# A change to a kernel

A Trainium2 kernel in Tile for eight cores. Each change is traced through the code before it is run; then its result is given, and at the end why.

## The inputs

From the reference program:

~~~python
kernel_name = 'mk_early_fusion_d1_tok_img1024_r4_38bcdd'
~~~

The reference program's inputs, by name, type and shape, before any split over the cores:

~~~text
x: bfloat16 [64, 3, 84, 84]
txt: bfloat16 [64, 77, 256]
L0_tok_W: bfloat16 [768, 256]
L0_attn_Wq: bfloat16 [256, 256]
L0_attn_Wk: bfloat16 [256, 256]
L0_attn_Wv: bfloat16 [256, 256]
L0_attn_gq: bfloat16 [16]
L0_attn_gk: bfloat16 [16]
L0_attn_Wo: bfloat16 [256, 256]
L0_attn_bo: bfloat16 [256]
L0_attn_ln_w: bfloat16 [256]
L0_attn_ln_b: bfloat16 [256]
L0_ffn_Wg: bfloat16 [256, 8]
L0_ffn_W1: bfloat16 [8, 256, 1024]
L0_ffn_b1: bfloat16 [8, 1024]
L0_ffn_W2: bfloat16 [8, 1024, 256]
L0_ffn_b2: bfloat16 [8, 256]
~~~

## The kernel

This version passes the check below.

~~~python
import concourse.bass as bass
import concourse.tile as tile
from concourse import mybir
BF = mybir.dt.bfloat16
F16 = mybir.dt.float16
F32 = mybir.dt.float32
I32 = mybir.dt.int32
U32 = mybir.dt.uint32
ALU = mybir.AluOpType
ACT = mybir.ActivationFunctionType
AX = mybir.AxisListType
NB, T, NI, NT, D = 8, 102, 25, 77, 256
E, F, CAP = 8, 1024, 3264
GROUPS = [(0, 2), (2, 5), (5, 8)]
EPS = 1e-5
THRESH, SHARP = 0.29514, 15.0
SL = 128
Q = 4
def input_shard_spec():
    m = ("core_a", "core_b", "hbm")
    return {"x": (m, None, None, None), "txt": (m, None, None)}
def kernel(tc, ins, outs):
    nc = tc.nc
    V, S, G, PE, SP = nc.vector, nc.scalar, nc.gpsimd, nc.tensor, nc.sync
    x, txt, out = ins["x"], ins["txt"], outs[0]
    PSUM = bass.MemoryType.PSUM
    from contextlib import ExitStack
    es = ExitStack()
    with es:
        cp = es.enter_context(tc.tile_pool(name="const", bufs=1))
        wk = es.enter_context(tc.tile_pool(name="work", bufs=2))
        psp = es.enter_context(tc.tile_pool(name="psp", bufs=4, space=PSUM))
        BANKS = {"ps": 4, "av": 2, "yp": 1, "lg": 1}
        def ps(name, shape=(128, 512), dt=F32, tag="ps"):
            return psp.tile(list(shape), dt, name=name, tag=tag, bufs=BANKS[tag])
        def after(later, earlier):
            tc.add_manual_dep(later.ins, earlier.ins.name,
                              mybir.DependencyInfo(mybir.DependencyClass.NoSync, mybir.DependencyReason.DATA),
                              reason="accumulation groups share a bank")
        def behind(later, earlier, why):
            tc.add_manual_dep(later.ins, earlier.ins.name,
                              mybir.DependencyInfo(mybir.DependencyClass.Sync, mybir.DependencyReason.DATA), reason=why)
        early = ExitStack()
        pre_p = early.enter_context(tc.tile_pool(name="early", bufs=1))
        xs = pre_p.tile([96, 5, 4, 84], BF, name="xs")
        xq = x[:, :, 0:80, :].rearrange("b c (pi j r) w -> j (b c) pi (r w)", pi=5, j=4)
        for j in range(4):
            (SP if j % 2 == 0 else S).dma_start(out=xs[24 * j:24 * j + 24].rearrange("p pi r w -> p pi (r w)"), in_=xq[j])
        Ht = pre_p.tile([NT, NB, D], BF, name="Ht")
        SP.dma_start(out=Ht[:], in_=txt[:, :, :].rearrange("b t d -> t b d"))
        wraw = {}
        for n in ("Wq", "Wk", "Wv", "Wo"):
            wraw[n] = cp.tile([128, 2, D], BF, name="r" + n)
        sv = cp.tile([128, 128], BF, name="sv")
        V.memset(sv[:], 0.0)
        SP.dma_start(out=sv[0:2, :], in_=ins["L0_attn_ln_w"][:].rearrange("(k p) -> k p", p=128))
        SP.dma_start(out=sv[2:4, :], in_=ins["L0_attn_ln_b"][:].rearrange("(k p) -> k p", p=128))
        ones = cp.tile([128, 128], BF, name="ones")
        G.memset(ones[:], 1.0)
        half = cp.tile([128, 8], F32, name="half")
        V.memset(half[:], -0.5)
        warm = cp.tile([1, 1], F32, name="warm")
        S.activation(warm[:], half[0:1, 0:1], ACT.Gelu)
        ident = cp.tile([128, 128], BF, name="ident")
        G.affine_select(out=ident[:], in_=ones[:], pattern=[[-1, 128]], compare_op=ALU.is_equal, fill=0.0,
                        base=0, channel_multiplier=1)
        for n in ("Wq", "Wk"):
            G.dma_start(out=wraw[n][:], in_=ins["L0_attn_" + n][:, :].rearrange("(k p) d -> p k d", p=128))
        tw = pre_p.tile([128, 6, D], BF, name="tw")
        G.dma_start(out=tw[:], in_=ins["L0_tok_W"][:, :].rearrange("(k p) d -> p k d", p=128))
        H = cp.tile([128, NB, D], F32, name="H")
        bo = cp.tile([128, D], BF, name="bo")
        wg = cp.tile([128, 2, E], BF, name="wg")
        b2 = cp.tile([128, E, D], BF, name="b2")
        W1 = cp.tile([128, E, 2, F], BF, name="W1")
        W2 = cp.tile([128, E, 8, D], BF, name="W2")
        b1r = cp.tile([128, E, 2, 128], BF, name="b1r")
        xp = pre_p.tile([96, 4, 400], BF, name="xp")
        scr = nc.dram_tensor("patch_scr", [600, 256], BF)
        for r in range(4):
            (S.copy if r % 2 == 0 else V.tensor_copy)(
                xp[:, r, :].rearrange("p (pw pi pj) -> p pw pi pj", pi=5, pj=5),
                xs[:, :, r, 0:80].rearrange("p pi (pj pw) -> p pw pi pj", pj=5))
        xst = SP.dma_start(out=scr[:, :].rearrange("r i -> (r i)").rearrange("(q j e) -> j q e", j=4, e=1600),
                           in_=xp[:].rearrange("p r e -> p (r e)"))
        un = pre_p.tile([128, 5, 256], BF, name="un")
        und = SP.dma_start(out=un[:120, :, :], in_=scr[:, :].rearrange("(a p) i -> p a i", p=120))
        upper = cp.tile([128, 128], BF, name="upper")
        hsel = cp.tile([128, 8], BF, name="hsel")
        htmp = cp.tile([128, 8], BF, name="htmp")
        G.affine_select(out=htmp[:], in_=ones[:, :8], pattern=[[-16, 8]], compare_op=ALU.is_ge, fill=0.0,
                        base=0, channel_multiplier=1)
        G.affine_select(out=hsel[:], in_=htmp[:], pattern=[[16, 8]], compare_op=ALU.is_ge, fill=0.0,
                        base=15, channel_multiplier=-1)
        hall = pre_p.tile([32, 4, 128], BF, name="hall")
        hall2 = pre_p.tile([32, 4, 128], BF, name="hall2")
        on4 = ones[:32, :].unsqueeze(1).broadcast_to([32, 4, 128])
        G.affine_select(out=hall[:], in_=on4, pattern=[[128, 4], [1, 128]], compare_op=ALU.is_ge, fill=0.0,
                        base=0, channel_multiplier=-16)
        G.affine_select(out=hall2[:], in_=hall[:], pattern=[[-128, 4], [-1, 128]], compare_op=ALU.is_ge, fill=0.0,
                        base=15, channel_multiplier=16)
        pk = pre_p.tile([32, 2, 16], F32, name="pk")
        G.affine_select(out=pk[:], in_=ones[:32, :32].rearrange("p (j k) -> p j k", j=2), pattern=[[-1, 2], [-2, 16]],
                        compare_op=ALU.is_equal, fill=0.0, base=0, channel_multiplier=1)
        vps = ps("vps", (128, 1024), BF)
        PE.transpose(vps[:, :4], sv[:4, :], ident[:4, :4])
        vT = cp.tile([128, 4], F32, name="vT")
        S.copy(vT[:], vps[:, :4])
        lnb = cp.tile([128, 2], BF, name="lnb")
        S.copy(lnb[:], vps[:, 2:4])
        wqk = cp.tile([128, 2, 2, D], BF, name="wqk")
        for i, n in enumerate(("Wq", "Wk")):
            for k in range(2):
                S.activation(wqk[:, k, i, :], wraw[n][:, k, :], ACT.Copy, scale=vT[:, k:k + 1])
        bps = ps("bps")
        for i, n in enumerate(("Wq", "Wk")):
            for m in range(2):
                for k in range(2):
                    mi = PE.matmul(bps[:, 2 * i + m:2 * i + m + 1], lhsT=wraw[n][:, k, 128 * m:128 * m + 128],
                                   rhs=lnb[:, k:k + 1], start=k == 0, stop=k == 1)
                    if i + m > 0 and k == 0:
                        after(mi, last)
                    last = mi
        bqk = cp.tile([128, 4], F32, name="bqk")
        S.copy(bqk[:], bps[:, :4])
        gv2 = cp.tile([2, 128], BF, name="gv2")
        G.dma_start(out=gv2[0:1, :], in_=ins["L0_attn_gq"][:].unsqueeze(0).unsqueeze(0).broadcast_to([1, 8, 16]))
        G.dma_start(out=gv2[1:2, :], in_=ins["L0_attn_gk"][:].unsqueeze(0).unsqueeze(0).broadcast_to([1, 8, 16]))
        cb = cp.tile([128, 1], F32, name="cb")
        G.memset(cb[:], -0.5 * SHARP * THRESH)
        G.affine_select(out=upper[:], in_=ones[:], pattern=[[1, 128]], compare_op=ALU.is_gt, fill=0.0,
                        base=0, channel_multiplier=-1)
        iof = cp.tile([128, 128], F32, name="iof")
        G.iota(iof[:], pattern=[[1, 128]], base=0, channel_multiplier=0, allow_small_or_imprecise_dtypes=True)
        ioe = cp.tile([128, E], F32, name="ioe")
        G.iota(ioe[:], pattern=[[SL, E]], base=0, channel_multiplier=0, allow_small_or_imprecise_dtypes=True)
        io16 = cp.tile([128, 128], F16, name="io16")
        G.tensor_scalar(io16[:], iof[:], -1000.0, 1.0, op0=ALU.add, op1=ALU.mult)
        onf = pre_p.tile([128, T], F32, name="onf")
        G.memset(onf[:], 1.0)
        shf = pre_p.tile([128, T], F32, name="shf")
        G.affine_select(out=shf[:], in_=onf[:], pattern=[[-1, T]], compare_op=ALU.is_equal, fill=0.0,
                        base=NI, channel_multiplier=1)
        shi = pre_p.tile([128, 4, NI], F32, name="shi")
        G.affine_select(out=shi[:], in_=onf[:, :NI].unsqueeze(1).broadcast_to([128, 4, NI]), pattern=[[-32, 4], [-1, NI]],
                        compare_op=ALU.is_equal, fill=0.0, base=0, channel_multiplier=1)
        trif = cp.tile([128, 8, 8], F32, name="trif")
        G.affine_select(out=trif[:], in_=onf[:, :64].rearrange("p (a b) -> p a b", a=8), pattern=[[1, 8], [-1, 8]],
                        compare_op=ALU.is_gt, fill=0.0, base=0, channel_multiplier=0)
        bsel = cp.tile([128, 4, SL], BF, name="bsel")
        G.affine_select(out=bsel[:], in_=ones[:].unsqueeze(1).broadcast_to([128, 4, SL]), pattern=[[-1, 4], [0, SL]],
                        compare_op=ALU.is_equal, fill=0.0, base=0, channel_multiplier=1)
        row0 = cp.tile([128, 128], BF, name="row0")
        G.affine_select(out=row0[:], in_=ones[:], pattern=[[0, 128]], compare_op=ALU.is_equal, fill=0.0,
                        base=0, channel_multiplier=1)
        RW = 3 * T + 128
        ress = [cp.tile([128, RW], F16, name=f"res{j}") for j in range(8)]
        for t_ in ress:
            G.memset(t_[:, 4 * T:], 0.0)
        for b_ in (b2, b1r):
            G.memset(b_[:], 0.0)
        for n in ("Wv", "Wo"):
            S.dma_start(out=wraw[n][:], in_=ins["L0_attn_" + n][:, :].rearrange("(k p) d -> p k d", p=128))
        hl = G.dma_start(out=H[NI:T, :, :], in_=txt[:, :, :].rearrange("b t d -> t b d"))
        rest = [hl,
                SP.dma_start(out=bo[:], in_=ins["L0_attn_bo"][:].unsqueeze(0).broadcast_to([128, D])),
                SP.dma_start(out=wg[:], in_=ins["L0_ffn_Wg"][:, :].rearrange("(k p) e -> p k e", p=128)),
                SP.dma_start(out=b2[0:1], in_=ins["L0_ffn_b2"][:, :].unsqueeze(0)),
                SP.dma_start(out=b1r[0:4], in_=ins["L0_ffn_b1"][:, :].rearrange("e (a f p) -> f e a p", a=2, p=128))]
        for w_ in rest:
            behind(w_, xst, "loads needed later queue behind the patches")
        for e in range(E):
            for w_ in (SP.dma_start(out=W1[:, e, :, :], in_=ins["L0_ffn_W1"][e].rearrange("(k p) f -> p k f", p=128)),
                       SP.dma_start(out=W2[:, e, :, :], in_=ins["L0_ffn_W2"][e].rearrange("(f p) d -> p f d", p=128))):
                behind(w_, und, "expert weights load behind the patches")
        def rsqrt(xv, rows, n, tag):
            y = wk.tile([128, n], F32, name="rs_y", tag=tag + "y")
            t = wk.tile([128, n], F32, name="rs_t", tag=tag + "t")
            ti = wk.tile([128, n], I32, name="rs_i", tag=tag + "i")
            r = slice(0, rows)
            V.tensor_scalar(ti[r], xv.bitcast(I32), 1, None, op0=ALU.logical_shift_right)
            V.tensor_scalar(y[r].bitcast(I32), ti[r], -1, 0x5F3759DF, op0=ALU.mult, op1=ALU.add)
            for _ in range(2):
                V.tensor_tensor(t[r], y[r], y[r], op=ALU.mult)
                V.scalar_tensor_tensor(t[r], t[r], -0.5, xv, op0=ALU.mult, op1=ALU.mult)
                V.scalar_tensor_tensor(y[r], t[r], 1.5, y[r], op0=ALU.add, op1=ALU.mult)
            return y
        def lnln(mv, rows, nb, tag, eng=V):
            ab = wk.tile([128, 2, nb], F32, name="ab", tag=tag + "ab")
            r = slice(0, rows)
            V.tensor_scalar(ab[r, 0, :], mv[r, :, 1], EPS, None, op0=ALU.add)
            V.tensor_scalar(ab[r, 1, :], mv[r, :, 1], 1.0 + EPS, EPS * EPS, op0=ALU.mult, op1=ALU.add)
            if eng is G:
                y = wk.tile([128, 2 * nb], F32, name="rs", tag=tag + "rs")
                G.tensor_tensor(y[r], ab[r].rearrange("p a b -> p (a b)"), half[r, :2 * nb], op=ALU.pow)
            else:
                y = rsqrt(ab[r].rearrange("p a b -> p (a b)"), rows, 2 * nb, tag)
            sc = wk.tile([128, nb], F32, name="sc", tag=tag + "sc")
            V.scalar_tensor_tensor(sc[r], ab[r, 1, :], 0.5, y[r, 0:nb], op0=ALU.mult, op1=ALU.mult)
            V.tensor_tensor(sc[r], sc[r], y[r, nb:2 * nb], op=ALU.mult)
            return y, sc
        x1T = cp.tile([128, 2, NB, T], BF, name="x1T")
        qp = cp.tile([128, 2, 2, NB, T], BF, name="qp")
        kk = cp.tile([128, 2, NB, T], BF, name="kk")
        def qkproj(w, cols, nb, half, t0, rawt, sqt, tag):
            for c in range(4):
                i, m = c // 2, c % 2
                pt = ps("qk")
                for k in range(2):
                    PE.matmul(pt[:, :cols], lhsT=wqk[:, k, i, 128 * m:128 * m + 128], rhs=x1T[:, k, half:half + nb, t0:t0 + w],
                              start=k == 0, stop=k == 1)
                S.activation(rawt[:, c, :], pt[:, :cols], ACT.Identity, bias=bqk[:, c:c + 1])
                V.tensor_tensor(sqt[:, c, :], rawt[:, c, :], rawt[:, c, :], op=ALU.mult)
        def invnorm(ss, rows, n, tag):
            y = pre_p.tile([128, n], F32, name="in_y", tag=tag + "y")
            t = pre_p.tile([128, n], F32, name="in_t", tag=tag + "t")
            ti = pre_p.tile([128, n], I32, name="in_i", tag=tag + "i")
            rn = pre_p.tile([128, n], BF, name="rn", tag=tag + "rn")
            r = slice(0, rows)
            V.tensor_scalar(ti[r], ss.bitcast(I32), 1, None, op0=ALU.logical_shift_right)
            V.tensor_scalar(y[r].bitcast(I32), ti[r], -1, 0x5F1FFFF9, op0=ALU.mult, op1=ALU.add)
            V.tensor_tensor(t[r], y[r], ss, op=ALU.mult)
            V.tensor_tensor(t[r], t[r], y[r], op=ALU.mult)
            V.scalar_tensor_tensor(t[r], t[r], -2.38924456, y[r], op0=ALU.add, op1=ALU.mult)
            V.tensor_scalar(rn[r], t[r], -0.703952253, 1e12, op0=ALU.mult, op1=ALU.min)
            return rn
        rawt, rnt, ssts, scts = [], [], [], []
        stt_ = wk.tile([128, NB, 6], F32, name="stt_", tag="stt_")
        mvt = wk.tile([128, NB, 2], F32, name="mvt", tag="mvt")
        sct_ = cp.tile([128, NB], F32, name="sct_")
        def text_ln(q):
            for b in range(Q * q, Q * q + Q):
                V.bn_stats(stt_[:NT, b, :], Ht[:, b, :])
            for b in range(Q * q, Q * q + Q):
                V.bn_aggr(mvt[:NT, b, :], stt_[:NT, b, :])
            rt, sc = lnln(mvt[:, Q * q:Q * q + Q, :], NT, Q, f"lt{q}", V if q == 0 else G)
            V.tensor_copy(sct_[:NT, Q * q:Q * q + Q], sc[:NT, :])
            tp = ps("x1p", (128, 2, Q, 128), BF)
            for bb in range(Q):
                b = Q * q + bb
                x1 = wk.tile([128, D], BF, name="x1", tag="x1", bufs=4)
                V.tensor_scalar(x1[:NT], Ht[:, b, :], mvt[:NT, b, 0:1], rt[:NT, Q + bb:Q + bb + 1], op0=ALU.subtract, op1=ALU.mult)
                for m in range(2):
                    PE.transpose(tp[:, m, bb, :NT], x1[:NT, 128 * m:128 * m + 128], ident[:NT, :NT])
            for m in range(2):
                (S.copy if m == 0 else V.tensor_copy)(x1T[:, m, Q * q:Q * q + Q, NI:T], tp[:, m, :, :NT])
        def text_qk(q):
            raw = pre_p.tile([128, 4, Q * NT], BF, name=f"raw{q}")
            sq = pre_p.tile([128, 4, Q * NT], BF, name="sq", tag=f"sq{q}")
            rawt.append(raw)
            qkproj(NT, Q * NT, Q, Q * q, NI, raw, sq, f"t{q}")
            sst = ps("sst", tag="lg" if q == 0 else "yp")
            for bb in range(Q):
                for c in range(4):
                    o0 = 32 * bb + 8 * c
                    PE.matmul(sst[:NT, o0:o0 + 8], lhsT=sq[:, c, NT * bb:NT * bb + NT], rhs=hsel[:], start=True, stop=True)
            rnt.append(invnorm(sst[:NT, :128], NT, 128, f"it{q}"))
        def text_norm(q):
            tp = ps("rnp", (128, Q, 256), BF)[:32]
            for bb in range(Q):
                PE.transpose(tp[:, bb, :NT], rnt[q][:NT, 32 * bb:32 * bb + 32], ident[:NT, :NT])
            rnT = wk.tile([32, Q, NT], BF, name="rnT", tag="rnT")
            S.copy(rnT[:], tp[:, :, :NT])
            for v in range(6):
                c = v // 2 if v < 4 else v - 2
                rb = ps("rb")
                PE.matmul(rb[:, :Q * NT], lhsT=hrow[:, v, :], rhs=rnT[:].rearrange("h b t -> h (b t)"), start=True, stop=True)
                o = (qp[:, v // 2, v % 2, :, :] if v < 4 else kk[:, v - 4, :, :])[:, Q * q:Q * q + Q, NI:T]
                if v >= 4:
                    rs_ = wk.tile([128, Q * NT], BF, name="rs_", tag="rs_")
                    S.copy(rs_[:], rb[:, :Q * NT])
                    rb = rs_
                (V if v < 4 else G).tensor_tensor(o, rb[:, :Q * NT].rearrange("p (b t) -> p b t", b=Q),
                                rawt[q][:, c, :].rearrange("p (b t) -> p b t", b=Q), op=ALU.mult)
        text_ln(0)
        text_qk(0)
        par = pre_p.tile([32, 2], F32, name="par")
        V.reduce_sum(par[:], pk[:], axis=AX.X)
        hrow = cp.tile([32, 6, 128], BF, name="hrow")
        for v in range(6):
            if v < 4:
                V.tensor_scalar(hrow[:, v, :], hall2[:, v // 2, :], par[:, v % 2:v % 2 + 1], None, op0=ALU.mult)
            else:
                V.tensor_copy(hrow[:, v, :], hall2[:, v - 2, :])
        gps = ps("gps", (128, 1024), BF)
        PE.transpose(gps[:, :2], gv2[:, :], ident[:2, :2])
        gT = cp.tile([128, 2], F32, name="gT")
        V.tensor_copy(gT[:], gps[:, :2])
        gsel = cp.tile([128, 2, 2, 32], BF, name="gsel")
        V.memset(gsel[:], 0.0)
        for i in range(2):
            for m in range(2):
                V.tensor_scalar(gsel[:, i, m, 16 * i + 8 * m:16 * i + 8 * m + 8], hsel[:], gT[:, i:i + 1], None, op0=ALU.mult)
        unT = pre_p.tile([128, 2, NB, 96], BF, name="unT")
        V.memset(unT[:, :, :, 75:96], 0.0)
        for hf in range(2):
            tp = ps("ups", (128, 1024), BF)
            for a in range(5):
                PE.transpose(tp[:, 120 * a:120 * a + 120], un[:120, a, 128 * hf:128 * hf + 128], ident[:120, :120])
            (V.tensor_copy if hf == 0 else S.copy)(unT[:, hf, :, :75], tp[:, :600].rearrange("p (b u) -> p b u", b=NB))
        sti = wk.tile([128, 2, 6], F32, name="sti", tag="sti")
        mvi = wk.tile([128, 2, 2], F32, name="mvi", tag="mvi")
        emb = []
        for q in range(2):
            ep_ = ps("emb", tag="av")
            emb.append(ep_)
            n = 0
            for j in range(3):
                for hf in range(2):
                    for bb in range(Q):
                        PE.matmul(ep_[32 * bb:32 * bb + 32, :D], lhsT=unT[:, hf, Q * q + bb, j:96:3], rhs=tw[:, 2 * j + hf, :],
                                  start=n == 0, stop=n == 5)
                    n += 1
            V.bn_stats(sti[:, q, :], ep_[:, :D])
            V.bn_aggr(mvi[:, q, :], sti[:, q, :])
        ri, sci = lnln(mvi, 128, 2, "li", G)
        for q in range(2):
            x1 = wk.tile([128, D], BF, name="x1i", tag="x1i")
            V.tensor_scalar(x1[:], emb[q][:, :D], mvi[:, q, 0:1], ri[:, 2 + q:3 + q], op0=ALU.subtract, op1=ALU.mult)
            tp = ps("x1ip", (128, 1024), BF, tag="lg" if q == 0 else "yp")
            for m in range(2):
                PE.transpose(tp[:, 128 * m:128 * m + 128], x1[:, 128 * m:128 * m + 128], ident[:])
            (V.tensor_copy if q == 0 else S.copy)(
                x1T[:, :, Q * q:Q * q + Q, 0:NI], tp[:, :256].rearrange("p (m b t) -> p m b t", m=2, b=Q)[:, :, :, :NI])
        text_norm(0)
        rawi = pre_p.tile([128, 4, NB * NI], BF, name="rawi")
        sqi = pre_p.tile([128, 4, NB * NI], BF, name="sqi")
        qkproj(NI, NB * NI, NB, 0, 0, rawi, sqi, "i")
        ssi = ps("ssi", tag="lg")
        for q in range(2):
            for c in range(4):
                PE.matmul(ssi[:100, 32 * q + 8 * c:32 * q + 8 * c + 8], lhsT=sqi[:, c, 100 * q:100 * q + 100], rhs=hsel[:],
                          start=True, stop=True)
        rni = invnorm(ssi[:100, :64], 100, 64, "ii")
        tp = ps("rnpi", (128, 1024), BF, tag="yp")
        for q in range(2):
            PE.transpose(tp[:32, 100 * q:100 * q + 100], rni[:100, 32 * q:32 * q + 32], ident[:100, :100])
        rnTi = wk.tile([32, 200], BF, name="rnTi", tag="rnTi")
        S.copy(rnTi[:], tp[:32, :200])
        for v in (0, 1, 4, 2, 3, 5):
            c = v // 2 if v < 4 else v - 2
            rb = ps("rbi")
            PE.matmul(rb[:, :NB * NI], lhsT=hrow[:, v, :], rhs=rnTi[:], start=True, stop=True)
            o = (qp[:, v // 2, v % 2, :, :] if v < 4 else kk[:, v - 4, :, :])[:, :, 0:NI]
            V.tensor_tensor(o, rb[:, :NB * NI].rearrange("p (b t) -> p b t", b=NB),
                            rawi[:, c, :].rearrange("p (b t) -> p b t", b=NB), op=ALU.mult)
        sc2 = cp.tile([128, NB, 2], F32, name="sc2")
        G.memset(sc2[:, :, 0], 1.0)
        def v_scale(q):
            sps = ps("sps", tag="yp")
            PE.matmul(sps[:T, 0:Q], lhsT=shf[:NT, :], rhs=sct_[:NT, Q * q:Q * q + Q], start=True, stop=False, skip_group_check=True)
            for bb in range(Q):
                PE.matmul(sps[:NI, bb:bb + 1], lhsT=shi[:, bb, :], rhs=sci[:, q:q + 1],
                          start=False, stop=bb == Q - 1, skip_group_check=True)
            V.tensor_copy(sc2[:T, Q * q:Q * q + Q, 1], sps[:T, :Q])
        v_scale(0)
        for q in range(2):
            for bb in range(Q):
                (V.tensor_copy if bb % 2 == 0 else S.copy)(H[0:NI, Q * q + bb, :], emb[q][32 * bb:32 * bb + NI, :D])
        for b in range(NB):
            G.tensor_tensor(H[:T, b, :], H[:T, b, :], bo[:T, :], op=ALU.add)
        GR = [{"gi": gi, "b0": b0, "nb": b1 - b0} for gi, (b0, b1) in enumerate(GROUPS)]
        state = {}
        cnt = cp.tile([128, 17], F32, name="cnt")
        V.memset(cnt[:], 0.0)
        top = cp.tile([1, 8], F32, name="top")
        V.memset(top[:], 0.0)
        mv2 = cp.tile([128, NB, 2], F32, name="mv2")
        def stage2(b):
            gt = wk.tile([128, 2, 16], F32, name="gt", tag="gt", bufs=3)
            gv = wk.tile([128, D], BF, name="gv", tag="gv", bufs=3)
            vp = ps("vp")
            for k in range(2):
                last = PE.matmul(vp[:T, :D], lhsT=x1T[:, k, b, :], rhs=wraw["Wv"][:, k, :], start=k == 0, stop=k == 1)
            n = 0
            for v in range(6):
                i, m = (0, v // 2) if v < 4 else (1, v - 4)
                mi = PE.matmul(vp[:T, 256:288], lhsT=qp[:, m, v % 2, b, :] if i == 0 else kk[:, m, b, :], rhs=gsel[:, i, m, :],
                               start=v == 0, stop=v == 5)
                if v == 0:
                    after(mi, last)
            V.tensor_tensor(gt[:T], vp[:T, 256:288].rearrange("p (a h) -> p a h", a=2),
                            sc2[:T, b, :].unsqueeze(2).broadcast_to([T, 2, 16]), op=ALU.mult)
            V.tensor_tensor(gv[:T].rearrange("p (h d) -> p h d", d=16), vp[:T, :D].rearrange("p (h d) -> p h d", d=16),
                            gt[:T, 1, :].unsqueeze(2).broadcast_to([T, 16, 16]), op=ALU.mult)
            yield
            for j in range(4):
                sp = ps("sp")
                for m in range(2):
                    PE.matmul(sp[:T, 2 * T * m:2 * T * m + 2 * T], lhsT=kk[32 * j:32 * j + 32, m, b, :],
                              rhs=qp[32 * j:32 * j + 32, m, :, b, :], start=True, stop=True)
                res = ress[4 * (b % 2) + j]
                S.activation(res[:T, :4 * T], sp[:T, :4 * T], ACT.Tanh, bias=cb[:T, 0:1], scale=0.5 * SHARP)
                if j % 2 == 1:
                    yield
            av = ps("av", tag="av")
            PE.matmul(av[:, :D], lhsT=ones[:T, :], rhs=gv[:T, :], start=True, stop=False, skip_group_check=True)
            for j in range(4):
                res = ress[4 * (b % 2) + j]
                for s4 in range(4):
                    h = 8 * (s4 // 2) + 2 * j + s4 % 2
                    mi = PE.matmul(av[:, 16 * h:16 * h + 16], lhsT=res[:T, T * s4:T * s4 + 128], rhs=gv[:T, 16 * h:16 * h + 16],
                                   start=False, stop=(j == 3 and s4 == 3), skip_group_check=True)
            coll = wk.tile([128, D], BF, name="coll", tag="coll")
            V.tensor_tensor(coll[:T].rearrange("p (h d) -> p h d", d=16), av[:T, :D].rearrange("p (h d) -> p h d", d=16),
                            gt[:T, 0, :].unsqueeze(2).broadcast_to([T, 16, 16]), op=ALU.mult)
            yield
            tp = ps("cp", (128, 1024), BF)
            for m in range(2):
                PE.transpose(tp[:, 128 * m:128 * m + T], coll[:T, 128 * m:128 * m + 128], ident[:T, :T])
            cT = wk.tile([128, 2, T], BF, name="cT", tag="cT")
            V.tensor_copy(cT[:], tp[:, :256].rearrange("p (m t) -> p m t", m=2)[:, :, :T])
            yield
            for k in range(2):
                PE.matmul(av[:T, 256:512], lhsT=cT[:, k, :], rhs=wraw["Wo"][:, k, :], start=k == 0, stop=k == 1)
            V.tensor_tensor(H[:T, b, :], H[:T, b, :], av[:T, 256:512], op=ALU.add)
            st2 = wk.tile([128, 6], F32, name="st2", tag="st2")
            V.bn_stats(st2[:T, :], H[:T, b, :])
            V.bn_aggr(mv2[:T, b, :], st2[:T, :])
        acc = cp.tile([128, 24], BF, name="acc")
        V.memset(acc[:], 0.0)
        for gd in GR:
            gd["x2"] = cp.tile([128, gd["nb"], D], BF, name=f"x2_{gd['gi']}")
            G.memset(gd["x2"][96:128], 0.0)
            gd["pm"] = cp.tile([128, gd["nb"], 8], F32, name=f"pm_{gd['gi']}")
            G.memset(gd["pm"][96:128], 0.0)
            gd["n"] = cp.tile([1, 12], I32, name=f"n32_{gd['gi']}")
            for j, c_ in enumerate((1, SL, 4, 2)):
                G.memset(gd["n"][:, 8 + j:9 + j], c_)
        def stage3(gd):
            gi, b0, nb, x2, pm, n32 = (gd[n] for n in ("gi", "b0", "nb", "x2", "pm", "n"))
            a2 = wk.tile([128, nb], F32, name="a2", tag="a2")
            V.tensor_scalar(a2[:T], mv2[:T, b0:b0 + nb, 1], EPS, None, op0=ALU.add)
            r2 = wk.tile([128, nb], F32, name="r2", tag="r2")
            G.tensor_tensor(r2[:T], a2[:T], half[:T, :nb], op=ALU.pow)
            nm = wk.tile([128, nb], F32, name="nm", tag="nm")
            V.scalar_tensor_tensor(nm[:T], mv2[:T, b0:b0 + nb, 0], -1.0, r2[:T], op0=ALU.mult, op1=ALU.mult)
            lgp = ps("lgp", tag="lg")
            x2T = wk.tile([128, nb, 2, T], BF, name="x2T", tag="x2T", bufs=1)
            for i in range(nb):
                if i % 2 == 0:
                    S.activation(x2[:T, i, :], H[:T, b0 + i, :], ACT.Identity, bias=nm[:T, i:i + 1], scale=r2[:T, i:i + 1])
                else:
                    V.tensor_scalar(x2[:T, i, :], H[:T, b0 + i, :], mv2[:T, b0 + i, 0:1], r2[:T, i:i + 1],
                                    op0=ALU.subtract, op1=ALU.mult)
            yield
            tp = ps("x2p", (128, nb, 2, 128), BF)
            for i in range(nb):
                for m in range(2):
                    PE.transpose(tp[:, i, m, :T], x2[:T, i, 128 * m:128 * m + 128], ident[:T, :T])
            V.tensor_copy(x2T[:], tp[:, :, :, :T])
            yield
            last = None
            for i in range(nb):
                for k in range(2):
                    mi = PE.matmul(lgp[:T, 8 * i:8 * i + 8], lhsT=x2T[:, i, k, :], rhs=wg[:, k, :], start=k == 0, stop=k == 1)
                    if last is not None and k == 0:
                        after(mi, last)
                    last = mi
            lg = wk.tile([128, nb, 8], F32, name="lg", tag="lg")
            S.copy(lg[:T].rearrange("p b e -> p (b e)"), lgp[:T, :8 * nb])
            mx = wk.tile([128, nb, 8], F32, name="mx", tag="mx")
            ix = wk.tile([128, nb, 8], U32, name="ix", tag="ix")
            for i in range(nb):
                V.max(mx[:T, i, :], lgp[:T, 8 * i:8 * i + 8])
            for i in range(nb):
                V.max_index(ix[:T, i, :], mx[:T, i, :], lg[:T, i, :])
            mk = cp.tile([128, nb, 24], BF, name=f"mk_{gi}")
            gd["mk"] = mk
            V.tensor_tensor(mk[:T, :, 0:16].rearrange("p b (k e) -> p b k e", k=2),
                            iof[:T, 0:8].unsqueeze(1).unsqueeze(1).broadcast_to([T, nb, 2, 8]),
                            ix[:T, :, 0:2].unsqueeze(3).broadcast_to([T, nb, 2, 8]), op=ALU.is_equal)
            V.tensor_tensor(mk[:T, :, 16:24], mk[:T, :, 0:8], mk[:T, :, 8:16], op=ALU.add)
            yield
            pp = lgp[:T, 32:32 + 24 * nb].rearrange("p (b e) -> p b e", e=24)
            mi = PE.matmul(pp, lhsT=upper[:T, :T], rhs=mk[:T], start=True, stop=False, skip_group_check=True)
            after(mi, last)
            for sh in range(1, nb):
                PE.matmul(pp[:, sh:nb, :], lhsT=ones[:T, :T], rhs=mk[:T, 0:nb - sh, :], start=False, stop=False, skip_group_check=True)
            last = PE.matmul(pp, lhsT=ones[:T, :T], rhs=acc[:T, :].unsqueeze(1).broadcast_to([T, nb, 24]),
                             start=False, stop=True, skip_group_check=True)
            for i in range(nb):
                mi = PE.matmul(lgp[0:1, 128:136], lhsT=ones[:T, 0:1], rhs=mk[:T, i, 16:24], start=i == 0, stop=i == nb - 1)
                if i == 0:
                    after(mi, last)
            V.tensor_scalar(n32[:, 0:8], lgp[0:1, 128:136], 1.0, float(SL), op0=ALU.max, op1=ALU.min)
            V.tensor_tensor(top[:], top[:], lgp[0:1, 128:136], op=ALU.max)
            V.scalar_tensor_tensor(pm[:T], mk[:T, :, 16:24], -1000.0, pp[:, :, 16:24], op0=ALU.mult, op1=ALU.add)
            Sm = late.tile([128, nb, E, SL], BF, name="S_", tag="S_")
            gd["S"] = Sm
            for e in range(E):
                for i in range(nb):
                    V.tensor_scalar(Sm[:, i, e, :], io16[:, :SL], pm[:, i, e:e + 1], None, op0=ALU.is_equal)
            lp = cp.tile([128, nb, 24], F32, name=f"lp_{gi}")
            gd["lp"] = lp
            V.tensor_copy(lp[:T], pp)
            for i in range(nb):
                G.tensor_tensor(acc[:T, 0:16], acc[:T, 0:16], mk[:T, i, 0:16], op=ALU.add)
            yield
            if gi < len(GROUPS) - 1:
                row = wk.tile([128, nb, 8], F32, name="row", tag="row")
                V.tensor_tensor(row[:T], lp[:T, :, 16:24], ioe[:T].unsqueeze(1).broadcast_to([T, nb, 8]), op=ALU.add)
                idf = wk.tile([128, 2, nb], F32, name="idf", tag="idf")
                rw = wk.tile([128, nb, 8], F32, name="rw", tag="rw")
                for kk_ in range(2):
                    V.tensor_tensor(rw[:T], row[:T], mk[:T, :, 8 * kk_:8 * kk_ + 8], op=ALU.mult)
                    V.reduce_sum(idf[:T, kk_, :], rw[:T], axis=AX.X)
                idx = cp.tile([128, 2, nb], U32, name=f"idx_{gi}")
                gd["idx"] = idx
                V.tensor_scalar(idx[:T], idf[:T], float(E * SL - 1), None, op0=ALU.min)
            d = wk.tile([128, nb, 8], F32, name="d", tag="d")
            V.tensor_tensor(d[:T], mx[:T, :, 0:1].broadcast_to([T, nb, 8]), lg[:T], op=ALU.subtract)
            th = wk.tile([128, nb, 8], F32, name="th", tag="th")
            S.activation(th[:T], d[:T], ACT.Tanh, scale=0.5)
            nu = wk.tile([128, nb, 8], F32, name="nu", tag="nu")
            V.tensor_scalar(nu[:T], th[:T], -1.0, 1.0, op0=ALU.mult, op1=ALU.add)
            V.tensor_scalar(th[:T], th[:T], 1.0, None, op0=ALU.add)
            V.reciprocal(th[:T], th[:T])
            V.tensor_tensor(nu[:T], nu[:T], th[:T], op=ALU.mult)
            z = wk.tile([128, nb], F32, name="z", tag="z")
            V.reduce_sum(z[:T], nu[:T], axis=AX.X)
            V.tensor_tensor(nu[:T], nu[:T], mk[:T, :, 8:16], op=ALU.mult)
            w12 = cp.tile([128, 2, nb], F32, name=f"w12_{gi}")
            gd["w12"] = w12
            V.reduce_sum(w12[:T, 1, :], nu[:T], axis=AX.X)
            V.tensor_scalar(z[:T], z[:T], 1e-9, 1.0, op0=ALU.mult, op1=ALU.add)
            V.tensor_tensor(z[:T], z[:T], w12[:T, 1, :], op=ALU.add)
            V.reciprocal(w12[:T, 0, :], z[:T])
            V.tensor_tensor(w12[:T, 1, :], w12[:T, 1, :], w12[:T, 0, :], op=ALU.mult)
        def exchange():
            thr = cp.tile([128, 16], F32, name="thr")
            state["thr"] = thr
            cps = ps("cps", tag="lg")
            PE.matmul(cps[:, :16], lhsT=ones[:T, :], rhs=acc[:T, 0:16], start=True, stop=True)
            V.tensor_copy(cnt[:, :16], cps[:, :16])
            V.reduce_max(cnt[0:1, 16:17], top[:], axis=AX.X)
            call = cp.tile([128, 8, 17], F32, name="call")
            with tc.collective(replica_groups=[list(range(8))], shared_outs=[call[:]], sems=1) as cc:
                (rs,) = cc.sems
                cc.remote_dma_broadcast_einops(call[:], cnt[:], remote_sem=rs, repeat="R p f -> S p R f")
                cc.wait_inc(rs, 16, acquire=[call[:]])
            pid = V.partition_id()
            pre = cp.tile([128, 8, 16], F32, name="pre")
            big = cp.tile([1, 2], F32, name="big")
            V.reduce_max(big[:, 0:1], call[0:1, :, 16], axis=AX.X)
            flag = cp.tile([1, 1], I32, name="flag")
            V.tensor_scalar(flag[:], big[:, 0:1], float(SL), None, op0=ALU.is_gt)
            state["flag"] = flag
            V.tensor_tensor(pre[:], call[:, :, 0:16], trif[:].rearrange("p a b -> p (a b)")[:, bass.ds(pid * 8, 8)].unsqueeze(2).broadcast_to([128, 8, 16]),
                            op=ALU.mult)
            off = cp.tile([128, 8], F32, name="off")
            V.reduce_sum(thr[:], pre[:].rearrange("p r e -> p e r"), axis=AX.X)
            V.reduce_sum(off[:], call[:, :, 0:8].rearrange("p r e -> p e r"), axis=AX.X)
            V.tensor_tensor(thr[:, 8:16], thr[:, 8:16], off[:], op=ALU.add)
            V.tensor_scalar(thr[:], thr[:], -1.0, float(CAP), op0=ALU.mult, op1=ALU.add)
        def experts(gd):
            gi, nb, x2, Sm = gd["gi"], gd["nb"], gd["x2"], gd["S"]
            gd["ydr"] = nc.dram_tensor(f"y_rows{gi}", [E * SL, D], BF)
            xes, hs, ys = {}, {}, {}
            ET = mybir.EngineType
            shp = {}
            for eng, et in ((PE, ET.PE), (S, ET.Activation), (V, ET.DVE)):
                _, nv = nc.values_load_multi_w_load_instructions(
                    gd["n"][0:1, :], engines=[et], min_val=1, max_val=SL,
                    skip_runtime_bounds_check_because="clamped to 1..SL when written")
                one, wide, four, two = nv[8:12]
                rg = [eng.shape_register(8 * (gi % 2) + e) for e in range(E)]
                rows2 = (one, one) if et == ET.PE else (wide, four) if et == ET.Activation else (wide, two)
                for e in range(E):
                    shp[et, e] = rg[e]
                for h in range(0, E, 4):
                    eng.move_shape(rg[h:h + 4], [[(one, nv[e]), rows2, (one, one), (one, one)] for e in range(h, h + 4)])
                if et == ET.PE:
                    rg = [eng.shape_register(16 + 8 * (gi % 2) + e) for e in range(E)]
                    for e in range(E):
                        shp["PE4", e] = rg[e]
                    for h in range(0, E, 4):
                        eng.move_shape(rg[h:h + 4], [[(one, nv[e]), (wide, four), (one, one), (one, one)] for e in range(h, h + 4)])
            def dispatch(ep):
                dp = ps("dp")[:].rearrange("p (a m s) -> p a m s", a=2, m=2)
                last = None
                for e2 in range(2):
                    for m in range(2):
                        for i in range(nb):
                            mi = PE.matmul(dp[:, e2, m, :].shape_from_register(shp[ET.PE, 2 * ep + e2]),
                                           lhsT=x2[:, i, 128 * m:128 * m + 128],
                                           rhs=Sm[:, i, 2 * ep + e2, :].shape_from_register(shp[ET.PE, 2 * ep + e2]),
                                           start=i == 0, stop=i == nb - 1)
                            if i == 0 and last is not None:
                                after(mi, last)
                            last = mi
                xe = late.tile([128, 2, 2, SL], BF, name="xe", tag="xe")
                for e2 in range(2):
                    r = shp[ET.DVE, 2 * ep + e2]
                    V.tensor_copy(xe[:, e2, :, :].shape_from_register(r), dp[:, e2, :, :].shape_from_register(r))
                xes[ep] = xe
            def layer1(e):
                hT = hTs[state.setdefault("hn", 0) % 3]
                state["hn"] += 1
                hs[e] = hT
                for a in range(2):
                    hp = ps("hp", (128, 4, SL))
                    PE.matmul(hp[:].shape_from_register(shp["PE4", e]), lhsT=b1r[:, e, a, :],
                              rhs=bsel[:].shape_from_register(shp["PE4", e]), start=True, stop=False, skip_group_check=True)
                    for f in range(4):
                        for m in range(2):
                            PE.matmul(hp[:, f, :].shape_from_register(shp[ET.PE, e]),
                                      lhsT=W1[:, e, m, 128 * (4 * a + f):128 * (4 * a + f) + 128],
                                      rhs=xes[e // 2][:, e % 2, m, :].shape_from_register(shp[ET.PE, e]),
                                      start=False, stop=(f == 3 and m == 1), skip_group_check=True)
                    r = shp[ET.Activation, e]
                    S.activation(hT[:, 4 * a:4 * a + 4, :].shape_from_register(r), hp[:].shape_from_register(r), ACT.Gelu)
            def layer2(e):
                ep, e2 = e // 2, e % 2
                if e2 == 0:
                    ys[ep] = ps("yp", (128, 2, D), tag="yp")
                yp = ys[ep]
                mi = PE.matmul(yp[:, e2, :], lhsT=row0[:], rhs=b2[:, e, :], start=True, stop=False)
                if "ylast" in state:
                    after(mi, state["ylast"])
                for f in range(8):
                    mi = PE.matmul(yp[:, e2, :], lhsT=hs[e][:, f, :], rhs=W2[:, e, f, :], start=False, stop=f == 7)
                state["ylast"] = mi
                if e2 == 1:
                    y = late.tile([128, 2, D], BF, name="y", tag="y" if gi < len(GROUPS) - 1 else f"yl{ep}", bufs=2 if gi < len(GROUPS) - 1 else 1)
                    if gi < len(GROUPS) - 1:
                        S.copy(y[:], yp[:])
                    else:
                        for h in range(2):
                            S.activation(y[:, h, :], yp[:, h, :], ACT.Copy, scale=gd["ws"][:, 2 * ep + h:2 * ep + h + 1])
                    gd.setdefault("y", []).append(y)
                    if gi < len(GROUPS) - 1:
                        SP.dma_start(out=gd["ydr"][256 * ep:256 * ep + 256, :].rearrange("(e s) d -> s e d", e=2), in_=y[:])
            dispatch(0)
            for e in range(E + 1):
                if e < E:
                    layer1(e)
                    if e % 2 == 0 and e // 2 + 1 < 4:
                        dispatch(e // 2 + 1)
                if e > 0:
                    layer2(e - 1)
                yield
        def weights(gd):
            gi, b0, nb = gd["gi"], gd["b0"], gd["nb"]
            mk, lp, w12, thr = gd["mk"], gd["lp"], gd["w12"], state["thr"]
            kf = cp.tile([128, nb, 16], F32, name=f"kf{gi}")
            gd["kf"] = kf
            V.tensor_tensor(kf[:T], lp[:T, :, 0:16], thr[:T].unsqueeze(1).broadcast_to([T, nb, 16]), op=ALU.is_lt)
            V.tensor_tensor(kf[:T], kf[:T], mk[:T, :, 0:16], op=ALU.mult)
            for kk_ in range(2):
                V.tensor_tensor(kf[:T, :, 8 * kk_:8 * kk_ + 8], kf[:T, :, 8 * kk_:8 * kk_ + 8],
                                w12[:T, kk_, :].unsqueeze(2).broadcast_to([T, nb, 8]), op=ALU.mult)
            wt = cp.tile([128, nb, 2], F32, name=f"wt{gi}")
            gd["wt"] = wt
            V.reduce_sum(wt[:T], kf[:T].rearrange("p b (k e) -> p b k e", k=2), axis=AX.X)
            if gi == len(GROUPS) - 1:
                wf = cp.tile([128, nb, 8], BF, name="wf")
                V.tensor_tensor(wf[:T], kf[:T, :, 0:8], kf[:T, :, 8:16], op=ALU.add)
                wsp = ps("wsp", tag="lg")
                last = None
                for e in range(E):
                    for i in range(nb):
                        mi = PE.matmul(wsp[:, e:e + 1], lhsT=gd["S"][:T, i, e, :], rhs=wf[:T, i, e:e + 1], start=i == 0, stop=i == nb - 1)
                        if i == 0 and last is not None:
                            after(mi, last)
                        last = mi
                ws = cp.tile([128, E], F32, name="ws")
                V.tensor_copy(ws[:], wsp[:, :E])
                gd["ws"] = ws
        def store(gd, i, fin, pool=None):
            b0 = gd["b0"]
            ev = (pool or evp).tile([128, 8, D], BF, name="ev", tag="ev")
            with tc.collective(replica_groups=[list(range(8))], shared_outs=[ev[:T]], sems=1) as cc:
                (rs,) = cc.sems
                cc.remote_dma_broadcast_einops(ev[:T], fin, remote_sem=rs, repeat="R p f -> S p R f")
                cc.wait_inc(rs, 16, acquire=[ev[:T]])
            ov = out[:, :, :].rearrange("(r b) t d -> t r b d", r=8)
            SP.dma_start(out=ov[0:96, :, b0 + i, :], in_=ev[0:96])
            (S if gd["gi"] == len(GROUPS) - 1 else G).dma_start(out=ov[96:T, :, b0 + i, :], in_=ev[96:T])
        def combine(gd):
            gi, b0, nb = gd["gi"], gd["b0"], gd["nb"]
            wt, idx = gd["wt"], gd["idx"]
            for i in range(nb):
                fin = late.tile([128, D], BF, name="fin", tag="fin")
                hy = late.tile([128, D], F32, name="hy", tag="hy")
                for kk_ in range(2):
                    yk = late.tile([128, D], BF, name="yk", tag=f"yk{kk_}")
                    G.indirect_dma_start(out=yk[:T, :], out_offset=None, in_=gd["ydr"][:, :],
                                         in_offset=bass.IndirectOffsetOnAxis(ap=idx[:T, kk_, i:i + 1], axis=0))
                    V.scalar_tensor_tensor(hy[:T] if kk_ == 0 else fin[:T, :], yk[:T, :], wt[:T, i, kk_:kk_ + 1],
                                           H[:T, b0 + i, :] if kk_ == 0 else hy[:T], op0=ALU.mult, op1=ALU.add)
                store(gd, i, fin[:T, :])
        def slots_T(gd):
            gd["ST"] = []
            for i in range(gd["nb"]):
                sp = ps("swp", (128, E, 128), BF)
                for e in range(E):
                    PE.transpose(sp[:, e, :T], gd["S"][:T, i, e, :], ident[:T, :T])
                ST = late.tile([128, E, T], BF, name="ST", tag=f"ST{i}", bufs=1)
                (V.tensor_copy if i % 2 == 0 else S.copy)(ST[:], sp[:, :, :T])
                gd["ST"].append(ST)
        def combine_last(gd):
            ops = [ps("op", tag="av" if i < 2 else "lg") for i in range(gd["nb"])]
            for e in range(E):
                for i in range(gd["nb"]):
                    PE.matmul(ops[i][:T, :D], lhsT=gd["ST"][i][:, e, :], rhs=gd["y"][e // 2][:, e % 2, :], start=e == 0, stop=e == E - 1)
                    if i == gd["nb"] - 1 and e < E - 1:
                        yield
            for i in range(gd["nb"]):
                fin = late.tile([128, D], BF, name="fin", tag="fin")
                V.tensor_tensor(fin[:T, :], ops[i][:T, :D], H[:T, gd["b0"] + i, :], op=ALU.add)
                store(gd, i, fin[:T, :])
        def dense(dp_):
            for gd in GR:
                nb, b0 = gd["nb"], gd["b0"]
                n = nb * T
                wd = dp_.tile([128, 3, E], F32, name="wd", tag="wd")
                V.tensor_tensor(wd[:T, :nb], gd["kf"][:T, :, 0:8], gd["kf"][:T, :, 8:16], op=ALU.add)
                tp = ps("xdp", (128, nb, 2, 128), BF)
                for i in range(nb):
                    for m in range(2):
                        PE.transpose(tp[:, i, m, :T], gd["x2"][:T, i, 128 * m:128 * m + 128], ident[:T, :T])
                xd = dp_.tile([128, 2, 3, T], BF, name="xd", tag="xd")
                V.tensor_copy(xd[:, :, :nb, :].rearrange("p m b t -> p b m t"), tp[:, :, :, :T])
                ac = dp_.tile([128, 3, D], F32, name="ac", tag="ac")
                V.tensor_copy(ac[:T, :nb], H[:T, b0:b0 + nb, :])
                for e in range(E):
                    hd = dp_.tile([128, 8, 3 * T], BF, name="hd", tag="hd")
                    for f in range(8):
                        hp = ps("hd_")
                        PE.matmul(hp[:, :n], lhsT=b1r[:, e, f // 4, :], rhs=bsel[:, f % 4, 0:1].broadcast_to([128, n]), start=True, stop=False)
                        for m in range(2):
                            PE.matmul(hp[:, :n], lhsT=W1[:, e, m, 128 * f:128 * f + 128],
                                      rhs=xd[:, m, :nb, :].rearrange("p b t -> p (b t)"), start=False, stop=m == 1)
                        S.activation(hd[:, f, :n], hp[:, :n], ACT.Gelu)
                    for i in range(nb):
                        yp = ps("yd", tag="av")
                        PE.matmul(yp[:T, :D], lhsT=row0[:, :T], rhs=b2[:, e, :], start=True, stop=False)
                        for f in range(8):
                            PE.matmul(yp[:T, :D], lhsT=hd[:, f, T * i:T * i + T], rhs=W2[:, e, f, :], start=False, stop=f == 7)
                        V.scalar_tensor_tensor(ac[:T, i, :], yp[:T, :D], wd[:T, i, e:e + 1], ac[:T, i, :], op0=ALU.mult, op1=ALU.add)
                for i in range(nb):
                    fin = dp_.tile([128, D], BF, name="find", tag="fin")
                    V.tensor_copy(fin[:T], ac[:T, i, :])
                    store(gd, i, fin[:T, :], dp_)
        def step(g, n=1):
            for _ in range(n):
                if next(g, "end") == "end":
                    return False
            return True
        att = [stage2(b) for b in range(NB)]
        rt_ = [stage3(gd) for gd in GR]
        ex = [experts(gd) for gd in GR]
        plan = {3: ("r0", "r0"), 4: ("r0", "r0"), 5: ("x0", "x0 r0"), 6: ("x0", "x0 r1"), 7: ("x0 r1", "x0 r1"),
                8: ("x0 r1", "x0 r1"), 9: ("x0 r2", "x1 r2")}
        def fill(r, part):
            for w in plan.get(r, ("", ""))[part].split():
                step((rt_ if w[0] == "r" else ex)[int(w[1])])
        for r in range(-1, NB + 2):
            if 0 <= r < NB:
                step(att[r])
            if 0 <= r - 2 < NB:
                step(att[r - 2])
            if 0 <= r - 1 < NB:
                step(att[r - 1])
            fill(r, 0)
            if 0 <= r + 1 < NB:
                step(att[r + 1])
            if 0 <= r < NB:
                step(att[r])
            if r == 0:
                text_ln(1)
                text_qk(1)
            if r == 1:
                text_norm(1)
                v_scale(1)
                early.close()
                fast = es.enter_context(ExitStack())
                late = fast.enter_context(tc.tile_pool(name="late", bufs=2, reuse_waits="tile"))
                evp = fast.enter_context(tc.tile_pool(name="evp", bufs=3, reuse_waits="tile"))
                hTs = [late.tile([128, 8, SL], BF, name=f"hT{j}", bufs=1) for j in range(3)]
                for t_ in hTs:
                    G.memset(t_[:], 0.0)
            fill(r, 1)
            if 0 <= r - 1 < NB:
                step(att[r - 1])
        step(rt_[2])
        step(ex[1], 2)
        step(rt_[2])
        step(ex[1], 2)
        step(rt_[2])
        step(ex[1])
        exchange()
        step(rt_[2])
        step(ex[1])
        weights(GR[0])
        combine(GR[0])
        slots_T(GR[2])
        step(ex[1], 9)
        weights(GR[1])
        weights(GR[2])
        step(ex[2], 3)
        combine(GR[1])
        last_ = combine_last(GR[2])
        for e in range(3, E + 1):
            step(ex[2])
            if e % 2 == 0:
                step(last_, 2)
        step(last_, 9)
        fast.close()
        flag = nc.values_load(state["flag"][0:1, 0:1], min_val=0, max_val=1, skip_runtime_bounds_check_because="a comparison")
        with tc.If(flag > 0):
            with tc.tile_pool(name="dense", bufs=2) as dp_:
                dense(dp_)
~~~

## The check

Each version is built for the chip and then run in the instruction-level simulator with its race detector on. The run must end, and the outputs must be finite and agree with the reference within bounds. A version can fail by a data race, a semaphore race, a deadlock, NaN or inf, wrong values, a read of memory that it has not written, or a refusal by the build. The simulator fills memory that was never written with NaN and refuses most reads of bytes that still belong to an earlier tile. Tile gives a tile its slot at its first write; tiles of one tag take their slots in the order in which the code first writes them, while other ready work may be reordered; a deadlock over slots is found when the kernel is built.

## Change 1, to the kernel above

~~~diff
--- before.py
+++ after.py
@@ -427,6 +427,10 @@
             gd["n"] = cp.tile([1, 12], I32, name=f"n32_{gd['gi']}")
             for j, c_ in enumerate((1, SL, 4, 2)):
                 G.memset(gd["n"][:, 8 + j:9 + j], c_)
+        def onehot(gd, ep):
+            for e in (2 * ep, 2 * ep + 1):
+                for i in range(gd["nb"]):
+                    V.tensor_scalar(gd["S"][:, i, e, :], io16[:, :SL], gd["pm"][:, i, e:e + 1], None, op0=ALU.is_equal)
         def stage3(gd):
             gi, b0, nb, x2, pm, n32 = (gd[n] for n in ("gi", "b0", "nb", "x2", "pm", "n"))
             a2 = wk.tile([128, nb], F32, name="a2", tag="a2")
@@ -488,9 +492,7 @@
             V.scalar_tensor_tensor(pm[:T], mk[:T, :, 16:24], -1000.0, pp[:, :, 16:24], op0=ALU.mult, op1=ALU.add)
             Sm = late.tile([128, nb, E, SL], BF, name="S_", tag="S_")
             gd["S"] = Sm
-            for e in range(E):
-                for i in range(nb):
-                    V.tensor_scalar(Sm[:, i, e, :], io16[:, :SL], pm[:, i, e:e + 1], None, op0=ALU.is_equal)
+            onehot(gd, 0)
             lp = cp.tile([128, nb, 24], F32, name=f"lp_{gi}")
             gd["lp"] = lp
             V.tensor_copy(lp[:T], pp)
@@ -633,6 +635,8 @@
                         SP.dma_start(out=gd["ydr"][256 * ep:256 * ep + 256, :].rearrange("(e s) d -> s e d", e=2), in_=y[:])
             dispatch(0)
             for e in range(E + 1):
+                if e % 2 == 0 and e // 2 + 1 < 4:
+                    onehot(gd, e // 2 + 1)
                 if e < E:
                     layer1(e)
                     if e % 2 == 0 and e // 2 + 1 < 4:
~~~

### Trace

1. The diff, hunk by hunk.
 - Hunk 1 adds `onehot(gd, ep)`, a VectorE loop over `e in (2*ep, 2*ep+1)` and every `i`. It reads `io16` and `gd["pm"]` and writes `gd["S"][:, i, e, :]` (tag `S_`, pool `late`, bufs=2).
 - Hunk 2 replaces the eight-expert fill in `stage3` by `onehot(gd, 0)`, so only e=0,1 are written there.
 - Hunk 3 calls `onehot(gd, e // 2 + 1)` inside `experts`, at e=0, 2, 4, for ep=1, 2, 3.
 - No PSUM bank, explicit semaphore, shape or pool size changes.

2. Names and operands. `gd["S"] = Sm` stands before `onehot(gd, 0)`, and `gd["pm"]` is a `cp` tile with bufs=1, set in the GR loop. The operation is the same fp16 input, fp32 [128,1] scalar and bf16 SBUF output. The Trainium skill's VectorE page lets a [P,1] scalar be read at its own dtype. `pm` rows 0..101 come from the `scalar_tensor_tensor` and rows 96..127 from the earlier memset, so all 128 partitions are written. This closes.

3. Does `dispatch` find its columns? `dispatch(0)` reads e=0,1, written in `stage3`. At trip e=0 `onehot(gd, 1)` writes e=2,3, then `layer1(0)`, then `dispatch(1)` reads e=2,3. At e=2 pair 2 (e=4,5) precedes `dispatch(2)`; at e=4 pair 3 (e=6,7) precedes `dispatch(3)`. At e=6 the test 4 < 4 is false. At e=8 it is false as well. Every `dispatch` read follows its write in trace order, so Tile draws the dependency.

4. Slots of `S_`. Three tiles share two slots: group 0, group 1, then group 2 in group 0's slot. `ex[0]` takes two steps each at r=5, 6, 7, 8 and one at r=9, nine in all, which covers e=0..8. Group 0's last one-hot write and read fall in its fifth step (r=7). Group 2's fourth `stage3` segment runs after the loop: `r2` gets segments 1 and 2 at r=9, then segments 3 and 4 from the next two `step(rt_[2])`. The release of group 0's tile depends only on work already traced, so no slot cycle arises.

5. Who else reads `gd["S"]`? Two more places, both for the last group:
 - `slots_T`: `PE.transpose(sp[:, e, :T], gd["S"][:T, i, e, :], ident[:T, :T])` for all e in 0..7.
 - `weights`: `lhsT=gd["S"][:T, i, e, :]` for all e in 0..7 when `gi == len(GROUPS) - 1`.

6. Are e=2..7 of group 2 written before those reads? The tail runs `exchange()`, `step(rt_[2])`, `step(ex[1])`, `weights(GR[0])`, `combine(GR[0])`, `slots_T(GR[2])`, `step(ex[1], 9)`, `weights(GR[1])`, `weights(GR[2])`, and only then `step(ex[2], 3)`. `experts` is a generator, so nothing of `ex[2]` runs before its first step, and `plan` holds no `x2`. At `slots_T(GR[2])` the tile holds only e=0,1, from `onehot(gd, 0)`. The transposes of e=2..7 therefore read bytes that no instruction has written under this tile.

7. What lies there? Group 2's tile is [128, 3, 8, 128] bf16, with 256 B per e and 2048 B per i. For i=0, e=2 the read covers bytes 512..767 of the slot. Group 0's tile is 2*2048 = 4096 B, so those bytes were last written as group 0's one-hot for e=2: an earlier tile's data. For i=2 the bytes 4096..6143 lie beyond group 0's extent and were not written by any `S_` tile in that slot.

8. Could the scheduler move the later writes ahead of the reads? `onehot(GR[2], 1)` is traced after the transposes, so the overlap is a write-after-read and Tile holds the write behind the read. The order is fixed wrong on every schedule, and is no race.

9. The `weights(GR[2])` matmuls read the same unwritten columns, also before `ex[2]`. Group 1 has no such readers: `combine` goes through `idx` and `ydr`. Group 0 likewise.

10. Weighing. Steps 2 to 4 leave the `dispatch` path sound. Steps 6 to 8 give a certain early read in `slots_T(GR[2])`, on every schedule: bytes that still belong to group 0's `S_` tile, which the simulator refuses before a wrong value could reach an output. The forecast is a read of another tile's or unwritten memory; wrong values would be the consequence only if that read went through.

Verdict before the run: it reads memory that it has not written, or goes out of bounds (chance of passing: 2 in 100).

### Result

The version produced NaN or inf.

~~~text
concourse.bass_interp.WorkerFailure: Worker process crashed during simulation: 1 (exit code 1), 2 (exit code 1), 3 (exit code 1), 4 (exit code 1), 5 (exit code 1), 6 (exit code 1), 7 (exit code 1), 8 (exit code 1)
Worker 1 raised bass_rust.NonfiniteError: swp_2348 has 4608 nan elements, 4.411764705882353%
(The other workers' errors are in this exception's `raised`, and on stderr.)
~~~

## Trying a fix

Step 6 found the early read in `slots_T(GR[2])`. The 104448 elements are 128 × 8 × 102; 4608 is 128 × 6 experts × 6 tokens, likely tokens 96..101 at i=2, beyond group 0's extent. Pairs 1 to 3 must be written there, covering `weights` too.

~~~diff
--- before.py
+++ after.py
@@ -636,5 +636,5 @@
             dispatch(0)
             for e in range(E + 1):
-                if e % 2 == 0 and e // 2 + 1 < 4:
+                if gi < len(GROUPS) - 1 and e % 2 == 0 and e // 2 + 1 < 4:
                     onehot(gd, e // 2 + 1)
                 if e < E:
@@ -696,4 +696,6 @@
                 store(gd, i, fin[:T, :])
         def slots_T(gd):
+            for ep in range(1, 4):
+                onehot(gd, ep)
             gd["ST"] = []
             for i in range(gd["nb"]):
~~~

Group 2's eight one-hot columns now stand complete before the transposes, the `weights` matmuls and every `dispatch` of `ex[2]`; groups 0 and 1 keep the deferred fill. The patch adds 18 VectorE writes at `slots_T` and removes the same 18 from `experts`, with no new tile, slot or bank. The small remaining risk is a fault that the NaN hid in the deferred fills of groups 0 and 1. Chance of passing: 93 in 100.

The patched version passed the check.

The pass confirms that the order of group 2's fills was the fault; it does not test either hunk alone, and the patched version was not run on a chip. The patch cures it. Group 2 gives up the deferral into `experts`, but its fill still leaves `stage3`. "Pairs 1 to 3 must be written there" is too strict: any place traced after group 2's `gd["S"] = Sm` and before the transposes in `slots_T(GR[2])` would do. "Likely tokens 96..101 at i=2" rests on arithmetic. Lying beyond group 0's extent does not by itself explain six tokens: the other 96 rows read as finite, probably because an earlier tile of 96 partitions, such as `xs` or `xp`, had left data there.

## Why change 1 failed

A read takes what was written before it in the order in which the code is traced; a write traced after the read is held behind it and cannot supply it. Before the change `stage3` filled all eight experts, which protected both readers.

On a chip the harm is real (not run): `combine_last` multiplies by `ST`, so stale selectors would give wrong outputs without any NaN check.

The trace in hindsight. The forecast of a failure by reading unwritten selectors was right; the class reported was NaN, not a refused read. Step 6 decided it, and the pass of the patched version bears it out.

Step 7 is false in "the bytes 4096..6143 lie beyond group 0's extent and were not written by any `S_` tile in that slot": `onehot(gd, 0)` for group 2 writes 4096 to 4607, leaving 4608 to 6143.

Step 10 is false in "which the simulator refuses before a wrong value could reach an output": no refusal is shown. The check does state a refusal for most reads of bytes that still belong to an earlier tile; the guess was that this read would be one of them.

The step counts of 4 and 6, the 256 B and 2048 B strides and the 4096 B recount correctly. On worker 1, the only one whose message is shown, the result settles that the fault is reported in `slots_T`, at the read of its PSUM tile `swp`, which the transposes wrote.

To carry over. When the fill of a tile is moved to a later place, such as a generator that is stepped later, list every other reader of that tile, per group, and check that each is traced after the code that now writes its columns.
